# A change to a kernel

A Trainium2 kernel in raw Bass. Each change is traced through the code before it is run; then its result is given, and at the end why.

## The inputs

From the reference program:

~~~python
kernel_name = 'mk_prb_d1_jaxref_r4_513f70'
~~~

The reference program's inputs, by name, type and shape:

~~~text
L0_attn_x: float32 [1, 2048, 512]
L0_attn_slope_rate: float32 [16, 1, 1]
L0_attn_W_qkvu: float32 [2048, 512]
L0_attn_W_out: float32 [512, 512]
L0_ffn_w_router: float32 [512]
L0_ffn_wq: float32 [512, 2048]
L0_ffn_bq: float32 [2048]
L0_ffn_wk: float32 [512, 1024]
L0_ffn_bk: float32 [1024]
L0_ffn_wv: float32 [512, 1024]
L0_ffn_bv: float32 [1024]
L0_ffn_wo: float32 [2048, 512]
L0_ffn_w_gate: float32 [512, 2048]
L0_ffn_w_up: float32 [512, 2048]
L0_ffn_w_down: float32 [2048, 512]
L0_ffn_ln1_w: float32 [512]
L0_ffn_ln2_w: float32 [512]
~~~

## The kernel

This version passes the check below. Parts that the changes do not touch are left out, as marked.

~~~python
import concourse.bass as bass
from concourse import mybir
from contextlib import ExitStack
P = 128
N_TOK, DM = 2048, 512
NH, DH = 16, 32
NK = DM // P
GROUP = 256
G = N_TOK // GROUP
CH = GROUP // P
N_TILES = N_TOK // P
SEL = N_TOK // 8
NS = SEL // P
# ... lines 14 to 17 left out
LN_AHEAD = 5
NX = 3
NBASE = 6
def build(nc, x, WT, WoT, s_hid, s_row, s_head, w_router, wq, bq, wk, bk, wv, bv, wo, w_gate, w_up,
# ... lines 22 to 24 left out
    V, S, T, Q = nc.vector, nc.scalar, nc.tensor, nc.gpsimd
# ... lines 26 to 31 left out
    with ctx:
# ... lines 33 to 39 left out
        XX = sb("XX", [P, 2 * NX, DM])
        small = sb("small", [P, 200])
        taken = [0]
        def col(n):
# ... lines 44 to 53 stand in the diff
        chosen_b = sb("chosen_b", [P, N_TILES], bf16)
        tok2 = sb("tok2", [P, N_TILES, 2], bf16)
        idx_f = sb("idx_f", [P, 2 * NS])
        idx = sb("idx", [P, NS], i32)
        wr_b = sb("wr_b", [P, DM])
        fsmall = sb("fsmall", [P, 48])
        slots = sb("slots", [P, SEL], bf16)
        ca = ExitStack()
        Wh, Wl = (sb(n, [P, NK, 4 * DM], f32r, ca) for n in ("Wh", "Wl"))
        Woh, Wol = (sb(n, [P, NK, DM], f32r, ca) for n in ("Woh", "Wol"))
        xTh, xTl = (sb(n, [P, 2, NK, GROUP], f32r, ca) for n in ("xTh", "xTl"))
        KT, QT, UT = (sb(n, [P, 2, NK, GROUP], f32, ca) for n in ("KT", "QT", "UT"))
        VT = sb("VT", [P, 2, CH, DM], f32, ca)
        BASE = sb("BASE", [P, NBASE, DM], f32, ca)
        kh, kl = (sb(n, [P, NK, P], f32r, ca) for n in ("kh", "kl"))
        QBh, QBl = (sb(n, [P, 2, 4, P], f32r, ca) for n in ("QBh", "QBl"))
        qdec, uo, sq = (sb(n, [P, NK, P], f32, ca) for n in ("qdec", "uo", "sq"))
        uoh, uol = (sb(n, [P, NK, P], f32r, ca) for n in ("uoh", "uol"))
        kdec = sb("kdec", [P, DM], f32, ca)
        DEC = sb("DEC", [P, NH, P], f32, ca)
        QD = sb("QD", [P, NK, P], f32, ca)
        KD = sb("KD", [P, DM], f32, ca)
# ... lines 76 to 82 left out
        X, XN = XX[:, 0:NX, :], XX[:, NX:, :]
# ... lines 84 to 86 left out
        sb("weights_there", [P, NK * 5 * DM * 2], f32, cm)
# ... lines 88 to 96 left out
        raw = [sb(f"raw{i}", [P, 4, DM], f32, cb) for i in range(2)]
        whi = [sb(f"whi{i}", [P, 4, DM], f32r, cb) for i in range(3)]
        wlo = [sb(f"wlo{i}", [P, 4, DM], f32r, cb) for i in range(3)]
        QRh = sb("QRh", [P, FH, SEL], f32r, cb)
        tab = sb("tab", [P, NS * 2 * FD], f32, cb)
# ... lines 102 to 109 left out
        Vh, Vl = (sb(n, [P, NS, FKV * FD], f32r, cb) for n in ("Vh", "Vl"))
        ao = sb("ao", [P, NS, DM], f32, cb)
# ... lines 112 to 116 left out
        PTh, PTl = (sb(n, [P, 2, 3 * P], f32r, cb) for n in ("PTh", "PTl"))
        OTh, OTl = (sb(n, [P, 2, SEL], f32r, cb) for n in ("OTh", "OTl"))
        sg = sb("sg", [P, 2, 2 * SEL], f32, cb)
# ... lines 120 to 126 stand in the diff
            return lambda i: w.rearrange("(h p) n -> p h n", p=P)[:, 4 * i:4 * i + 4, :]
        source = {"K": wide(wk), "V": wide(wv), "Q": wide(wq), "O": tall(wo), "G": wide(w_gate), "U": wide(w_up),
                  "D": tall(w_down)}
        order = ["K0", "K1", "V0", "Q0", "V1", "Q1", "Q2", "O0", "Q3", "O1", "O2", "O3",
                 "G0", "U0", "G1", "U1", "D0", "G2", "U2", "D1", "G3", "U3", "D2", "D3"]
        block_of = {k: n for n, k in enumerate(order)}
# ... lines 133 to 144 left out
        split_after = {2: "Q3", 6: "O1", 7: "O2", 10: "O3", 12: "G0", 15: "U0"}
        B = [ctx.enter_context(nc.psum_tensor(f"bank{i}", [P, 512], f32)) for i in range(8)]
# ... lines 147 to 152 left out
        def sems(names):
            return [ctx.enter_context(nc.semaphore(n)) for n in names.split()]
        class Chain:
            def __init__(self, eng, done):
                self.eng, self.done, self.n = eng, done, 0
            def link(self, ins):
                self.n += 1
                ins.then_inc(self.done, 1)
                self.eng.wait_ge(self.done, self.n)
        x_in = sems("x_in_0 x_in_1 x_in_2")
        const_in, sbc_in, score_out = sems("const_in sbc_in score_out")
        w_raw = sems("w_raw_k w_raw_q w_raw_v w_raw_u w_raw_o")
        stored = sems("stored_even stored_odd")
        raw_in = sems("raw_in_even raw_in_odd")
        part_in, picked, scattered = sems("part_in picked scattered")
# ... lines 168 to 184 stand in the diff
        ot_ps, ot_hi, ot_lo, wo_ps, gate_ok = sems("ot_ps ot_hi ot_lo wo_ps gate_ok")
        ao_ok, g_ps, u_ps, sg_ok, mt_ok, mt_hi, mt_lo = sems("ao_ok g_ps u_ps sg_ok mt_ok mt_hi mt_lo")
        down_ps, delta_ok = sems("down_ps delta_ok")
        def last_use(b):
# ... lines 189 to 191 left out
            if k in "KVQ":
                return unit_ps, [u for u, (name, _) in enumerate(units) if name == order[b]][-1] + 1
# ... lines 194 to 201 left out
        def _(sp):
            def load_x(M):
                if M >= NX:
                    sp.wait_ge(base_ok, M - NX + 1)
                sp.dma_start(X[:, M % NX, :], x_t[M]).then_inc(x_in[M % NX], 16)
# ... lines 207 to 211 left out
            def store(N):
                sp.wait_ge(final_ok, N + 1)
# ... lines 214 to 216 left out
            for n, q in enumerate((1, 0, 2, 3)):
                sp.dma_start(raw_qkvu[n], WT_v[:, :, q * DM:(q + 1) * DM]).then_inc(w_raw[n], 16)
# ... lines 219 to 224 left out
            load_x(NX), load_x(NX + 1)
            for N in slots_of_chunks:
                M = N + LN_AHEAD
                if N >= 2:
                    store(N - 2)
                if M < N_TILES:
                    if M + 2 < N_TILES and M + 2 > NX + 1:
                        load_x(M + 2)
                    if M % 4 == 3:
                        sp.wait_ge(score_ok, M + 1)
                        sp.dma_start(scores_t[:, M - 3:M + 1], score_all[:, M - 3:M + 1],
                                     allow_slow_non_contiguous=True).then_inc(score_out, 16)
                if N == N_TILES - XT_AHEAD:
                    sp.wait_ge(score_out, 16 * N_TILES // 4)
                    sp.wait_ge(xt_ps, N_TILES), sp.wait_ge(base_ok, N_TILES)
# ... lines 240 to 259 left out
        def _(act):
            def weights_hi(n):
                act.wait_ge(w_raw[n], 16)
# ... lines 263 to 273 stand in the diff
                bank = xt_bank(M)
                S.activation(xTh[:, M // CH % 2, :, M % CH * P:(M % CH + 1) * P], tiles4(bank[:]), ACT.Copy)\
                    .then_inc(xt_hi, 1)
            def evacuate(tile):
# ... lines 278 to 280 left out
                if j == 0:
                    used = CH * max(g - 1, 0)
                    if name == "K":
                        act.wait_ge(w_lo, 1), act.wait_ge(k_lo, used), act.wait_ge(kt_ps, used), act.wait_ge(k_hi, used)
                    if name == "Q":
                        act.wait_ge(w_lo, 2), act.wait_ge(q_lo, 2 * used), act.wait_ge(q_dec, used)
# ... lines 287 to 293 left out
                else:
                    dst = {"K": KT, "Q": QT, "U": UT}[name][:, g % 2, 2 * j:2 * j + 2, :].rearrange("p k m -> p (k m)")
                S.activation(dst, B[2 + tile % 2][:], ACT.Silu if name in "KQ" else ACT.Copy).then_inc(proj_sb, 1)
            def k_high(N):
                act.wait_ge(proj_sb, NPROJ * (N // CH) + 2)
                act.wait_ge(s_ps, 2 * N), act.wait_ge(k_lo, N)
                cols = slice(N % CH * P, (N % CH + 1) * P)
                S.activation(kh[:], KT[:, N // CH % 2, :, cols], ACT.Copy).then_inc(k_hi, 1)
            def q_high(N, half):
                act.wait_ge(proj_sb, NPROJ * (N // CH) + 4), act.wait_ge(bm_ok, 1)
                act.wait_ge(s_ps, 2 * N + half), act.wait_ge(q_lo, 2 * N + half)
                cols = slice(N % CH * P, (N % CH + 1) * P)
                for r in range(4):
                    rows = slice(DH * r, DH * r + DH)
                    ins = S.activation(QBh[rows, :, r, :], QT[rows, N // CH % 2, 2 * half:2 * half + 2, cols], ACT.Copy)
                ins.then_inc(q_hi, 1)
            def count_marks(tiles):
                for n in tiles:
# ... lines 312 to 321 stand in the diff
                    S.activation(DEC[:, h, :], lag, ACT.Exp, scale=nshead[:, h:h + 1])
                if part:
                    for k in range(NK):
                        S.activation(QD[:, k, :], ahead, ACT.Exp, scale=nshid[:, k:k + 1])
                    S.activation(bdec, shid, ACT.Exp, scale=-float(P))
                    S.activation(KD[:], KD[:], ACT.Exp, scale=age).then_inc(decays_ok, 1)
            def block_hi(b):
                act.wait_ge(raw_in[b % 2], 16 * (b // 2 + 1))
# ... lines 330 to 345 stand in the diff
                    evacuate(tiles[0])
                count_marks(rank_in.get((N, 0), ()))
# ... lines 348 to 354 stand in the diff
                    xt_high(N + XT_AHEAD)
                    decay_tables(0)
# ... lines 357 to 365 stand in the diff
                if 0 <= N < N_TILES - 1:
                    k_high(N + 1)
                    q_high(N + 1, 0)
# ... lines 369 to 379 left out
                if N >= 0:
                    act.wait_ge(uo_ok, N + 1)
                    act.wait_ge(rms_ps, N)
                    S.activation(sq[:], tiles4(B[4][:]), ACT.Square).then_inc(sq_ok, 1)
                    act.wait_ge(out_ps, N), act.wait_ge(uo_lo, N)
# ... lines 385 to 392 stand in the diff
                    act.wait_ge(unit_ps, len(units))
                else:
                    act.wait_ge(kt_ps, N_TILES - 1), act.wait_ge(k_lo, N_TILES)
                    act.wait_ge(q_lo, 2 * N_TILES)
                for k in range(NK):
                    act.wait_ge(ht_ps, NK // 2 * n + k // 2 + 1)
                    ins = S.activation(HTh[:, k, :], B[k // 2][:, (k % 2) * SEL:(k % 2 + 1) * SEL], ACT.Copy,
                                       scale=ln12[:, n, k:k + 1])
                    if k % 2:
                        ins.then_inc(ht_hi, 1)
            def unit_bias(u):
# ... lines 404 to 409 left out
                for i in range(2):
                    head = 4 * int(k[1]) + 2 * p + i + (FKV if k[0] == "Q" else 0)
                    ins = S.activation(qb[:, u % 2, i, :], B[u % 2][:, i * SEL:(i + 1) * SEL], ACT.Identity,
                                       bias=bqk[:, head:head + 1])
                ins.then_inc(unit_b, 1)
            def unit_dst(u, part):
                k, p = units[u]
                i = int(k[1])
                if k[0] == "V":
                    return (Vh, Vl)[part][:, p, i * DM:(i + 1) * DM]
                dst = ((KRh, KRl) if k[0] == "K" else (QRh, QRl))[part]
                return dst[:, 4 * i + 2 * p:4 * i + 2 * p + 2, :].rearrange("p h m -> p (h m)")
# ... lines 422 to 432 stand in the diff
                unit_bias(u)
                if u:
                    unit_high(u - 1)
# ... lines 436 to 438 left out
            S.activation(gate, sel_score, ACT.Exp, scale=-1.0).then_inc(gate_ok, 1)
            for h in range(STEPS):
                p, g = h - PT_AT, h - PV_AT
                if 0 <= p < FH:
# ... lines 443 to 445 left out
                    S.activation(PTh[:, p % 2, :], B[4][:, 0:3 * P], ACT.Copy).then_inc(pt_hi, 1)
                for u in units_of_step.get(h - 1, ()):
                    unit_high(u)
                if h < FH:
# ... lines 450 to 452 left out
                    for t, cols in ((0, slice(0, P)), (1, slice(P, 3 * P))):
                        ins = S.activation(PR[:, h % 2, cols], SM[:, h % 2, cols], ACT.Exp, scale=float(FD) ** -0.5,
                                           bias=ntop[:, h % 2, t:t + 1], accum_out=psum_[:, h % 2, t:t + 1])
                    ins.then_inc(exp_ok, 1)
                if 0 <= g < FH:
# ... lines 458 to 460 left out
                    S.activation(OTh[:, g % 2, :], B[5][:, 0:SEL], ACT.Copy).then_inc(ot_hi, 1)
                for u in units_of_step.get(h, ()):
# ... lines 463 to 470 stand in the diff
            block_hi(14)
            hidden_high(1)
            for j in range(4):
                for p in range(2):
# ... lines 475 to 478 left out
                    S.activation(sg[:, m % 2, :], B[m % 2][:], ACT.Silu).then_inc(sg_ok, 1)
                block_hi(block_of[f"G{j}"] + 3) if block_of[f"G{j}"] + 3 < len(order) else None
                for p in range(2):
                    m = 2 * j + p
                    act.wait_ge(mt_ok, m + 1)
                    S.activation(QRh[:, 2 * m:2 * m + 2, :].rearrange("p h m -> p (h m)"), staged[:, m % 2, :],
                                 ACT.Copy).then_inc(mt_hi, 1)
                for b in range(block_of[f"G{j}"] + 4, (block_of[f"G{j + 1}"] if j < 3 else len(order)) + 3):
                    if b < len(order):
                        block_hi(b)
# ... lines 489 to 507 stand in the diff
                                ALU.mult).then_inc(xn_ok, 1)
            def router(M):
                dve.wait_ge(const_in, 64), dve.wait_ge(xn_ok, M + 1)
                V.tensor_tensor_reduce(out=kv_new[:].rearrange("p k m -> p (k m)"), in0=XN[:, M % NX, :], in1=wr_b[:],
                                       scale=1.0, scalar=0.0, op0=ALU.mult, op1=ALU.add,
                                       accum_out=score_all[:, M:M + 1]).then_inc(score_ok, 1)
            def xt_low(M):
                at = slice(M % CH * P, (M % CH + 1) * P)
# ... lines 516 to 518 left out
            def weights_lo(n):
                dve.wait_ge(w_hi, n + 1)
                q = (1, 0, 2, 3, 0)[n]
                dst, hi, src = (Wl[:, :, q * DM:(q + 1) * DM], Wh[:, :, q * DM:(q + 1) * DM], raw_qkvu[n]) \
                    if n < 4 else (Wol[:], Woh[:], raw_wo)
                V.tensor_tensor(dst, src, hi.bitcast(f32), ALU.subtract).then_inc(w_lo, 1)
            def compare(tiles):
                for n in tiles:
                    me = score_all[:, n:n + 1]
                    marks = above_me[n % 2]
                    if n == 0:
                        dve.wait_ge(sbc_in, 16), dve.wait_ge(score_ok, N_TILES)
# ... lines 531 to 536 left out
                    V.scalar_tensor_tensor(out=ties[:, n * P:(n + 1) * P], in0=s_bc[:, n * P:(n + 1) * P], scalar=me,
                                           in1=below[:], op0=ALU.is_equal, op1=ALU.mult,
                                           accum_out=n_eq[:, n:n + 1]).then_inc(tied, 1)
            def choose_tokens():
                dve.wait_ge(counted, N_TILES), dve.wait_ge(tied, N_TILES)
                ch.link(V.tensor_tensor(rank, n_ge, n_eq, ALU.add))
                V.tensor_scalar(chosen, rank, float(SEL), None, ALU.is_lt)
                V.tensor_scalar(chosen_b[:], rank, float(SEL), None, ALU.is_lt).then_inc(rank_ok, 1)
            def place_tokens():
                dve.wait_ge(cnt_ps, 1), dve.wait_ge(rank_ok, 1)
                ch.link(V.tensor_copy(n_gt, B[5][:, N_TILES:2 * N_TILES]))
                ch.link(V.tensor_tensor_scan(before, n_gt, n_ge, 0.0, ALU.add, ALU.bypass))
                ch.link(V.tensor_tensor(before, before, n_gt, ALU.subtract))
                ch.link(V.tensor_tensor(place, B[5][:, 0:N_TILES], before, ALU.add))
                ch.link(V.tensor_scalar(n_eq, chosen, -float(N_TOK), float(N_TOK), ALU.mult, ALU.add))
                ch.link(V.tensor_tensor(place, place, n_eq, ALU.add))
# ... lines 553 to 555 left out
            def token_indices():
                dve.wait_ge(idx_ps, 1)
                ch.link(V.tensor_copy(idx_f[:], B[5][:, 0:2 * NS]))
                for t in range(NS):
                    ins = V.scalar_tensor_tensor(out=idx[:, t:t + 1], in0=idx_f[:, 2 * t + 1:2 * t + 2],
                                                 scalar=float(P), in1=idx_f[:, 2 * t:2 * t + 1], op0=ALU.mult,
                                                 op1=ALU.add)
                ins.then_inc(idx_ok, 1)
            def q_low(N, half):
                dve.wait_ge(q_hi, 2 * N + half + 1), dve.wait_ge(s_ps, 2 * N + half)
                cols = slice(N % CH * P, (N % CH + 1) * P)
                for r in range(4):
                    rows = slice(DH * r, DH * r + DH)
# ... lines 569 to 571 left out
            def mask(N, half):
                dve.wait_ge(s_ps, 2 * N + half + 1), dve.wait_ge(pv_ps, N), dve.wait_ge(dec_ok, 1)
                for b in range(2):
                    heads = slice(8 * half + 4 * b, 8 * half + 4 * b + 4)
                    V.tensor_tensor(A[:, heads, :], tiles4(score_bank(N, half, b)[:]), DEC[:, heads, :], ALU.mult)\
                        .then_inc(masked, 1)
            def state_part(N):
                dve.wait_ge(kv_ps, N + 1), dve.wait_ge(bm_ok, 1)
                dve.wait_ge(score_ok, min(N + LN_AHEAD + 1, N_TILES)), dve.wait_ge(state_ok, N)
# ... lines 581 to 588 stand in the diff
            for M in range(CH):
                ln_stats(M)
            for M in range(CH):
# ... lines 592 to 599 left out
            V.tensor_scalar(nshead, shead, -1.0, None, ALU.mult)
            V.tensor_scalar(nshid, shid, -1.0, None, ALU.mult).then_inc(slopes_ok, 1)
            dve.wait_ge(iota_ok, 3)
            V.tensor_scalar(lag, lag, 0.0, None, ALU.max).then_inc(lag_ok, 1)
            for M in range(NX):
                router(M)
                dve.wait_ge(score_ok, M + 1)
            ch.link(V.memset(BM[:], 0.0))
# ... lines 608 to 613 left out
            for N in slots_of_chunks:
                M = N + LN_AHEAD
# ... lines 616 to 623 left out
                if 0 <= N < N_TILES - 1:
                    dve.wait_ge(kt_ps, N + 1), dve.wait_ge(kv_ps, N)
                    V.tensor_tensor(kdec[:], B[5][:], KD[:], ALU.mult).then_inc(k_dec, 1)
# ... lines 627 to 633 left out
                if M < N_TILES:
# ... lines 635 to 637 left out
                    if N < 0:
                        dve.wait_ge(score_ok, M + 1)
# ... lines 640 to 652 left out
                if N == -1:
                    dve.wait_ge(decays_ok, 1), dve.wait_ge(masks_ok, 3)
                    V.tensor_tensor(DEC[:], DEC[:], tri[:].unsqueeze(1).to_broadcast([P, NH, P]), ALU.mult)\
                        .then_inc(dec_ok, 1)
                compare(rank_in.get((N, 2), ()))
                if N >= 0:
                    at = slice(N % CH * P, (N % CH + 1) * P)
                    dve.wait_ge(pv_ps, N + 1), dve.wait_ge(uo_hi, N), dve.wait_ge(uo_lo, N)
                    V.tensor_tensor(uo[:], tiles4(B[4][:]), UT[:, N // CH % 2, :, at], ALU.mult).then_inc(uo_ok, 1)
            dve.wait_ge(picked, 16 * 2 * NS)
            def normed(n, src):
# ... lines 664 to 672 stand in the diff
            def hidden_low(n):
                for k in range(NK):
                    dve.wait_ge(ht_hi, NK // 2 * n + k // 2 + 1)
                    V.scalar_tensor_tensor(out=HTl[:, k, :], in0=B[k // 2][:, (k % 2) * SEL:(k % 2 + 1) * SEL],
                                           scalar=ln12[:, n, k:k + 1], in1=HTh[:, k, :].bitcast(f32), op0=ALU.mult,
                                           op1=ALU.subtract).then_inc(ht_lo, 1)
            def low_of(dst, src, high, done):
                V.tensor_tensor(dst, src, high.bitcast(f32), ALU.subtract).then_inc(done, 1)
            for t in range(NS):
                ins = V.bn_stats(stats[:, t, :], xs[:, t, :])
# ... lines 683 to 691 stand in the diff
            ch.link(ins)
            normed(0, xsn)
            final(N_TILES - 1)
            hidden_low(0)
            dve.wait_ge(final_ok, N_TILES), dve.wait_ge(stored[0], 8 * N_TILES), dve.wait_ge(stored[1], 8 * N_TILES)
            for t in range(NS):
                ch.link(V.tensor_tensor_reduce(out=ao[:, t, :], in0=xsn[:, t, :], in1=wr_b[:], scale=1.0, scalar=0.0,
                                               op0=ALU.mult, op1=ALU.add, accum_out=sel_score[:, t:t + 1]))
            dve.wait_ge(tab_ps, 1)
            V.tensor_copy(CS[:].rearrange("p a m -> p (a m)"), B[2][:]).then_inc(cs_ok, 1)
            def stage(u):
# ... lines 703 to 705 left out
                if k[0] == "V":
                    dve.wait_ge(unit_ps, u + 1), dve.wait_ge(part_in, 16 * 5)
                    i = int(k[1])
                    V.tensor_tensor(staged[:, u % 2, :], B[u % 2][:], bvb[:, i * DM:(i + 1) * DM], ALU.add)\
# ... lines 710 to 715 left out
                V.tensor_tensor(rope1[:], both, CS[:, 0, :].unsqueeze(1).to_broadcast([P, 2, SEL]), ALU.mult)
                for a, b in ((0, half), (half, 0)):
                    ins = V.tensor_tensor(rope2[a:a + half], both[b:b + half],
                                          CS[b:b + half, 1, :].unsqueeze(1).to_broadcast([half, 2, SEL]), ALU.mult)
                ch.link(ins)
                V.tensor_tensor(staged[:, u % 2, :].rearrange("p (a m) -> p a m", a=2), rope1[:], rope2[:],
                                ALU.add).then_inc(staged_ok, 1)
            def unit_low(u):
# ... lines 724 to 726 left out
                if k[0] == "V":
                    low_of(Vl[:, p, i * DM:(i + 1) * DM], staged[:, u % 2, :], Vh[:, p, i * DM:(i + 1) * DM], unit_lo)
                else:
                    hi, lo = (KRh, KRl) if k[0] == "K" else (QRh, QRl)
                    heads = slice(4 * i + 2 * p, 4 * i + 2 * p + 2)
# ... lines 732 to 739 left out
            for h in range(STEPS):
                if h < FH:
# ... lines 742 to 744 left out
                    for t, cols in ((0, slice(0, P)), (1, slice(P, 3 * P))):
                        ins = V.tensor_tensor_reduce(out=SM[:, h % 2, cols], in0=B[2 + h % 2][:, cols], in1=causal[:, cols],
                                                     scale=1.0, scalar=-3.0e38, op0=ALU.add, op1=ALU.max,
# ... lines 748 to 778 left out
            ch.link(V.reciprocal(gate, gate))
            dve.wait_ge(wo_ps, FH)
            for t in range(NS):
                ins = V.tensor_tensor(xs[:, t, :], xsn[:, t, :], B[6 + t][:], ALU.add)
            ch.link(ins)
            normed(1, xs)
            hidden_low(1)
            for j in range(4):
                for p in range(2):
# ... lines 788 to 791 left out
                    V.tensor_tensor(staged[:, m % 2, :], sg[:, m % 2, :], B[2 + m % 2][:], ALU.mult)\
# ... lines 793 to 799 left out
            for t in range(NS):
                ins = V.tensor_tensor(ao[:, t, :], B[6 + t][:], ao[:, t, :], ALU.add)
            ch.link(ins)
            for t in range(NS):
                V.tensor_scalar(hs[:, t, :], ao[:, t, :], gate[:, t:t + 1], None, ALU.mult).then_inc(delta_ok, 1)
        @block.gpsimd
        def _(pool):
            Q.iota(lag, pattern=[[1, P]], base=0, channel_multiplier=-1, allow_small_or_imprecise_dtypes=True)\
                .then_inc(iota_ok, 1)
            Q.iota(ahead, pattern=[[1, P]], base=1, channel_multiplier=0, allow_small_or_imprecise_dtypes=True)\
                .then_inc(iota_ok, 1)
            Q.iota(age, pattern=[[0, 1]], base=1 - P, channel_multiplier=1, allow_small_or_imprecise_dtypes=True)\
                .then_inc(iota_ok, 1)
            Q.memset(ident[:], 0.0).then_inc(pool_chain, 1)
            Q.memset(tri[:], 1.0).then_inc(pool_chain, 1)
            Q.memset(below[:], 1.0).then_inc(pool_chain, 1)
            Q.memset(above[:], 1.0).then_inc(pool_chain, 1)
            Q.memset(ones_sq[:], 1.0)
            pool.wait_ge(pool_chain, 4)
            Q.affine_select(out=ident[:], in_=ident[:], compare_op=ALU.not_equal, fill=1.0, base=0,
                            pattern=[[-1, P]], channel_multiplier=1).then_inc(masks_ok, 1)
            Q.affine_select(out=tri[:], in_=tri[:], compare_op=ALU.is_ge, fill=0.0, base=0,
                            pattern=[[1, P]], channel_multiplier=-1).then_inc(masks_ok, 1)
            Q.affine_select(out=below[:], in_=below[:], compare_op=ALU.is_gt, fill=0.0, base=0,
                            pattern=[[-1, P]], channel_multiplier=1).then_inc(masks_ok, 1)
            Q.affine_select(out=above[:], in_=above[:], compare_op=ALU.is_gt, fill=0.0, base=0,
                            pattern=[[1, P]], channel_multiplier=-1)
            Q.iota(slots[:], pattern=[[1, SEL]], base=0, channel_multiplier=0, allow_small_or_imprecise_dtypes=True)
            Q.iota(tok2[:, :, 0], pattern=[[0, N_TILES]], base=0, channel_multiplier=1,
# ... lines 829 to 834 stand in the diff
                    pool.wait_ge(stored[M % 2], 16 * ((M - NBASE) // 2 + 1))
                elif M == NBASE - 1:
                    pool.wait_ge(decays_ok, 1)
                Q.tensor_tensor(BASE[:, M % NBASE, :], X[:, M % NX, :], XN[:, M % NX, :], ALU.add)\
                    .then_inc(base_ok, 1)
            def weights_lo(n):
                pool.wait_ge(w_hi, n + 1)
                Q.tensor_tensor(Wl[:, :, n * DM:(n + 1) * DM], raw_qkvu[n], Wh[:, :, n * DM:(n + 1) * DM].bitcast(f32),
                                ALU.subtract).then_inc(w_lo_pool, 1)
            def q_decayed(N):
                pool.wait_ge(inter_ps, N), pool.wait_ge(decays_ok, 1), pool.wait_ge(proj_sb, NPROJ * (N // CH) + 4)
                Q.tensor_tensor(qdec[:], QT[:, N // CH % 2, :, N % CH * P:(N % CH + 1) * P], QD[:], ALU.mult)\
                    .then_inc(q_dec, 1)
            def state_decayed(N):
                pool.wait_ge(state_ok, N), pool.wait_ge(bm_ok, 1)
                Q.tensor_tensor(state_dec[:], state[:], bdec.unsqueeze(2).to_broadcast([P, NK, P]), ALU.mult)\
                    .then_inc(state_dk, 1)
            def new_state(N):
                pool.wait_ge(kv_masked, N + 1), pool.wait_ge(state_dk, N + 1)
                Q.tensor_tensor(state[:], kv_new[:], state_dec[:], ALU.add).then_inc(state_ok, 1)
            def k_low(N):
                pool.wait_ge(k_hi, N + 1)
                Q.tensor_tensor(kl[:], KT[:, N // CH % 2, :, N % CH * P:(N % CH + 1) * P], kh[:].bitcast(f32),
                                ALU.subtract).then_inc(k_lo, 1)
            def uo_low(N):
                pool.wait_ge(uo_hi, N + 1), pool.wait_ge(out_ps, N)
                Q.tensor_tensor(uol[:], uo[:], uoh[:].bitcast(f32), ALU.subtract).then_inc(uo_lo, 1)
            def gather():
                pool.wait_ge(idx_ok, 1)
                for t in range(NS):
                    for dst, src in ((xs[:, t, :], x), (tab[:, t * 2 * FD:(t + 1) * 2 * FD], rope)):
                        Q.indirect_dma_start(out=dst, out_offset=None, in_=src,
                                             in_offset=bass.IndirectOffsetOnAxis(ap=idx[:, t:t + 1], axis=0))\
                            .then_inc(picked, 16)
            def block_lo(b):
                pool.wait_ge(fw_hi, b + 1)
# ... lines 871 to 879 stand in the diff
                if N >= 1:
                    uo_low(N - 1)
                if N >= 0 and N < N_TILES - 1:
                    q_decayed(N + 1)
                if -1 <= N < N_TILES - 1:
# ... lines 885 to 890 stand in the diff
                    new_state(N)
                if -1 <= N < N_TILES - 1:
                    state_decayed(N + 1)
                if N == N_TILES - 1:
# ... lines 895 to 900 stand in the diff
            for blk in (0, 2):
                Q.affine_select(out=causal[:, blk * P:(blk + 1) * P], in_=causal[:, blk * P:(blk + 1) * P],
                                compare_op=ALU.is_ge, fill=-1.0e38, base=0, pattern=[[-1, P]], channel_multiplier=1)\
# ... lines 904 to 909 stand in the diff
                                     in_=hs[:, t, :], in_offset=None, compute_op=ALU.add).then_inc(scattered, 16)
            pool.wait_ge(scattered, 16 * NS)
        @block.tensor
        def _(pe):
            def split_matmuls(dst, lhs, rhs, first, last):
                (lh, ll), (rh, rl) = lhs, rhs
                T.matmul(dst, lh, rh, start=first, stop=False)
                T.matmul(dst, lh, rl, start=False, stop=False)
                return T.matmul(dst, ll, rh, start=False, stop=last)
            def transposed(M):
                pe.wait_ge(xn_ok, M + 1), pe.wait_ge(masks_ok, 1)
                if M >= 2:
                    pe.wait_ge(xt_lo, M), pe.wait_ge(k_dec, max(M - XT_AHEAD + 1, 0))
                for k in range(NK):
                    ins = T.transpose(xt_bank(M)[:, k * P:(k + 1) * P], XN[:, M % NX, k * P:(k + 1) * P], ident[:])
# ... lines 925 to 927 left out
            def project(tile, beside=nothing):
                g, i = tile // NPROJ, tile % NPROJ
                name, j = "KQVU"[i // 2], i % 2
                lo = {"Q": 0, "K": DM, "V": 2 * DM, "U": 3 * DM}[name]
                if i == 0:
                    pe.wait_ge(xt_lo, CH * (g + 1))
                if g == 0 and j == 0:
                    if name in "KQ":
                        pe.wait_ge(w_lo, 1 + i // 2)
# ... lines 937 to 942 left out
                for step in range(steps):
                    if name == "V":
                        k, n = step // 3, step % 3
                        xt, w = ((xTh, Wh), (xTh, Wl), (xTl, Wh))[n]
                        ins = T.matmul(bank[:], xt[:, g % 2, k, j * P:(j + 1) * P], w[:, k, lo:lo + DM],
                                       start=step == 0, stop=step == steps - 1)
                    else:
                        for m in (2 * step, 2 * step + 1):
                            half, k, n = m // steps, m % steps // 3, m % 3
                            cols = slice(lo + (2 * j + half) * P, lo + (2 * j + half + 1) * P)
                            w, xt = ((Wh, xTh), (Wh, xTl), (Wl, xTh))[n]
                            ins = T.matmul(bank[:, half * GROUP:(half + 1) * GROUP], w[:, k, cols], xt[:, g % 2, k, :],
# ... lines 955 to 969 left out
                ins.then_inc(s_ps, 1)
            def rms(N, step):
                if step == 2:
# ... lines 973 to 983 stand in the diff
                ins.then_inc(out_ps, 1)
            def inside(N, step):
                if step == 2:
                    pe.wait_ge(masked, 4 * N + 4)
                if step % 3 == 2:
                    j = step // 3
                    for r in range(4):
                        h = 4 * j + r
                        ins = T.matmul(B[4][DH * r:DH * r + DH, j * P:(j + 1) * P],
# ... lines 993 to 998 left out
            for N in slots_of_chunks:
# ... lines 1000 to 1016 left out
                if N < N_TILES - 1:
                    pe.wait_ge(xt_lo, min(N + XT_AHEAD, N_TILES))
                    for k in range(NK):
                        ins = T.transpose(B[5][:, k * P:(k + 1) * P], KT[:, buf, k, N % CH * P:(N % CH + 1) * P],
# ... lines 1021 to 1024 left out
                for j in range(NK):
                    ins = T.matmul(B[4][:, j * P:(j + 1) * P], state[:, j, :], qdec[:, j, :], start=j == 0,
# ... lines 1027 to 1065 left out
            def hidden_transposed(n):
                pe.wait_ge(hs_ok, n + 1)
                pe.wait_ge(masked, 4 * N_TILES)
                if n == 0:
                    pe.wait_ge(final_ok, N_TILES)
                for k in range(NK):
# ... lines 1072 to 1074 left out
                    if k % 2:
                        ins.then_inc(ht_ps, 1)
# ... lines 1077 to 1100 left out
            pe.wait_ge(picked, 16 * 2 * NS), pe.wait_ge(masked, 4 * N_TILES)
# ... lines 1102 to 1106 left out
            ins.then_inc(tab_ps, 1)
# ... lines 1108 to 1163 left out
            def down(j):
# ... lines 1165 to 1167 left out
                if j == 0:
                    pe.wait_ge(hs_ok, 2), pe.wait_ge(ao_ok, 1)
# ... lines 1170 to 1210 left out
~~~

## The check

Each version is built for the chip and then run in the instruction-level simulator with its race detector on. The run must end, and the outputs must be finite and agree with the reference within bounds. A version can fail by a data race, a semaphore race, a deadlock, NaN or inf, wrong values, a read of memory that it has not written, or a refusal by the build. The simulator fills memory that was never written with NaN and refuses most reads of bytes that still belong to an earlier tile.

## Change 1, to the kernel above

~~~diff
--- before.py
+++ after.py
@@ -44,10 +44,11 @@
             taken[0] += n
             assert taken[0] <= 200
             return small[:, taken[0] - n:taken[0]]
-        rstd, sd_ln = col(NX), col(NX)
+        rstd, var_eps = col(NX), col(NX)
         shid, nshid, bdec = col(NK), col(NK), col(NK)
         shead, nshead = col(NH), col(NH)
-        age, eps_ln, eps_rms, ones1, sd_o, r_o = (col(1) for _ in range(6))
+        age, eps_rms, mean1, ms_o, r_o = (col(1) for _ in range(5))
+        minus_half = col(NX)
         score_all, n_ge, n_gt, n_eq, rank, chosen, place, before = (col(N_TILES) for _ in range(8))
         stats = sb("stats", [P, NX, 6])
         mv = sb("mv", [P, NX, 2])
@@ -120,7 +121,7 @@
         cb.close()
         hs, xsn, xs = XX[:, 0:NS, :], XX[:, NS:2 * NS, :], XX[:, 2 * NS:, :]
         top, ntop, psum_, pinv = (fsmall[:, 4 * n:4 * n + 4].rearrange("p (a b) -> p a b", a=2) for n in range(4))
-        sel_score, gate, sumsq, sd_s, r_s = (fsmall[:, 16 + 2 * n:18 + 2 * n] for n in range(5))
+        sel_score, gate, sumsq, ms_s, r_s = (fsmall[:, 16 + 2 * n:18 + 2 * n] for n in range(5))
         def wide(w):
             return lambda i: w.rearrange("(k p) n -> p k n", p=P)[:, :, i * DM:(i + 1) * DM]
         def tall(w):
@@ -168,17 +169,17 @@
         consts, slopes_ok, iota_ok, masks_ok, tok_ok, lag_ok = sems("consts slopes_ok iota_ok masks_ok tok_ok lag_ok")
         decays_ok, dec_ok, bm_ok, causal_ok = sems("decays_ok dec_ok bm_ok causal_ok")
         w_hi, w_lo, w_lo_pool = sems("w_hi w_lo w_lo_pool")
-        var_ok, sd_ln_ok, xn_ok, score_ok, base_ok = sems("var_ok sd_ln_ok xn_ok score_ok base_ok")
+        var_ok, rstd_ok, xn_ok, score_ok, base_ok = sems("var_ok rstd_ok xn_ok score_ok base_ok")
         xt_ps, xt_hi, xt_lo, proj_ps, proj_sb = sems("xt_ps xt_hi xt_lo proj_ps proj_sb")
         k_hi, q_hi, k_lo, q_lo, q_dec, kt_ps, k_dec = sems("k_hi q_hi k_lo q_lo q_dec kt_ps k_dec")
         s_ps, masked, inter_ps, kv_ps, kv_masked, pv_ps = sems("s_ps masked inter_ps kv_ps kv_masked pv_ps")
         state_dk, state_ok, uo_ok, sq_ok, uo_hi, uo_lo = sems("state_dk state_ok uo_ok sq_ok uo_hi uo_lo")
-        rms_ps, sd_o_ok, out_ps, final_ok = sems("rms_ps sd_o_ok out_ps final_ok")
+        rms_ps, ms_o_ok, r_o_ok, out_ps, final_ok = sems("rms_ps ms_o_ok r_o_ok out_ps final_ok")
         compared, tied, counted = sems("compared tied counted")
         rank_ok, cnt_ps, oh_ok, idx_ps, idx_ok = sems("rank_ok cnt_ps oh_ok idx_ps idx_ok")
         dve_chain, pool_chain = sems("dve_chain pool_chain")
         fw_hi, fw_lo = sems("fw_hi fw_lo")
-        var_s_ok, sd_s_ok, hs_ok, ht_ps, tab_ps = sems("var_s_ok sd_s_ok hs_ok ht_ps tab_ps")
+        var_s_ok, r_s_ok, hs_ok, ht_ps, tab_ps = sems("var_s_ok r_s_ok hs_ok ht_ps tab_ps")
         cs_ok, ht_hi, ht_lo = sems("cs_ok ht_hi ht_lo")
         unit_ps, unit_b, staged_ok, unit_hi, unit_lo = sems("unit_ps unit_b staged_ok unit_hi unit_lo")
         sc_ps, sm_ok, exp_ok, pn_ok, pt_ps, pt_hi, pt_lo = sems("sc_ps sm_ok exp_ok pn_ok pt_ps pt_hi pt_lo")
@@ -263,11 +264,6 @@
                 q = (1, 0, 2, 3, 0)[n]
                 dst, src = (Wh[:, :, q * DM:(q + 1) * DM], raw_qkvu[n]) if n < 4 else (Woh[:], raw_wo)
                 S.activation(dst, src, ACT.Copy).then_inc(w_hi, 1)
-            def ln_sd(first, count):
-                act.wait_ge(var_ok, first + count), act.wait_ge(consts, 1)
-                s = first % NX
-                S.activation(sd_ln[:, s:s + count], mv[:, s:s + count, 1], ACT.Sqrt, bias=eps_ln)\
-                    .then_inc(sd_ln_ok, count)
             def xt_high(M):
                 act.wait_ge(xt_ps, M + 1)
                 act.wait_ge(proj_ps, NPROJ * max(M // CH - 1, 0))
@@ -312,10 +308,9 @@
                     act.wait_ge(compared, n + 1)
                     S.activation(above_me[n % 2], above_me[n % 2], ACT.Copy, accum_out=n_ge[:, n:n + 1])\
                         .then_inc(counted, 1)
-            def rms_sd(N):
-                act.wait_ge(rms_ps, N + 1)
-                act.wait_ge(final_ok, N)
-                S.activation(sd_o, B[7][:, 0:1], ACT.Sqrt, scale=1.0 / DM, bias=eps_rms).then_inc(sd_o_ok, 1)
+            def mean_square(N):
+                act.wait_ge(rms_ps, N + 1), act.wait_ge(r_o_ok, N)
+                S.activation(ms_o, B[7][:, 0:1], ACT.Identity, bias=eps_rms).then_inc(ms_o_ok, 1)
             def decay_tables(part):
                 act.wait_ge(iota_ok, 3), act.wait_ge(lag_ok, 1), act.wait_ge(slopes_ok, 1)
                 for h in range(part * NH // 2, (part + 1) * NH // 2):
@@ -330,16 +325,13 @@
                 act.wait_ge(*last_use(b - 3))
                 S.activation(whi[b % 3][:], raw[b % 2][:], ACT.Copy).then_inc(fw_hi, 1)
             act.wait_ge(consts, 1)
-            S.activation(sd_ln[:, NX - 1:NX], eps_ln, ACT.Sqrt)
-            ln_sd(0, CH)
+            S.activation(ms_o, eps_rms, ACT.Silu)
             xt_high(0)
             xt_high(1)
             weights_hi(0)
-            ln_sd(CH, 1)
             weights_hi(1)
             for N in slots_of_chunks:
                 tiles = proj_tiles(N)
-                M = N + LN_AHEAD
                 if N >= 0:
                     q_high(N, 1)
                 if tiles:
@@ -348,7 +340,6 @@
                 if N == -2:
                     weights_hi(2)
                 if N == -1:
-                    ln_sd(M, 1)
                     k_high(0)
                     q_high(0, 0)
                     evacuate(tiles[1])
@@ -357,9 +348,7 @@
                     evacuate(tiles[2])
                     decay_tables(1)
                 if N >= 1:
-                    rms_sd(N - 1)
-                if M < N_TILES and N != -1:
-                    ln_sd(M, 1)
+                    mean_square(N - 1)
                 if tiles and N != -1:
                     evacuate(tiles[1])
                 count_marks(rank_in.get((N, 1), ()))
@@ -385,8 +374,6 @@
                     S.activation(uoh[:], uo[:], ACT.Copy).then_inc(uo_hi, 1)
                 if tiles:
                     evacuate(tiles[3])
-            def norm_sd(n, func_input, scale, bias):
-                S.activation(sd_s, func_input, ACT.Sqrt, scale=scale, bias=bias).then_inc(sd_s_ok, 1)
             def hidden_high(n):
                 act.wait_ge(part_in, 16 * 5)
                 if n:
@@ -422,11 +409,7 @@
             def unit_high(u):
                 act.wait_ge(staged_ok, u + 1)
                 S.activation(unit_dst(u, 0), staged[:, u % 2, :], ACT.Copy).then_inc(unit_hi, 1)
-            act.wait_ge(var_s_ok, 1)
-            norm_sd(0, mv[:, 0:NS, 1], 1.0, eps_ln)
-            rms_sd(N_TILES - 1)
-            act.wait_ge(var_s_ok, 2)
-            norm_sd(1, sumsq, 1.0 / DM, eps_rms)
+            mean_square(N_TILES - 1)
             hidden_high(0)
             block_hi(2)
             for u in range(before_heads):
@@ -463,8 +446,6 @@
                     unit_bias(u)
                 if h in split_after:
                     block_hi(block_of[split_after[h]])
-            act.wait_ge(var_s_ok, 3)
-            norm_sd(2, sumsq, 1.0 / DM, eps_rms)
             for t in range(NS):
                 ins = S.activation(ao[:, t, :], B[6 + t][:], ACT.Copy)
             ins.then_inc(ao_ok, 1)
@@ -489,19 +470,19 @@
         @block.vector
         def _(dve):
             ch = Chain(dve, dve_chain)
-            V.memset(eps_ln, 1e-5)
-            V.memset(ones1, 1.0)
+            V.memset(minus_half, -0.5)
+            V.memset(mean1, 1.0 / DM)
             V.memset(eps_rms, 1e-6).then_inc(consts, 1)
             def ln_stats(M):
                 s = M % NX
                 dve.wait_ge(x_in[s], 16 * (M // NX + 1))
-                dve.wait_ge(xn_ok, max(M - NX + 1, 0))
+                dve.wait_ge(xn_ok, max(M - NX + 1, 0)), dve.wait_ge(rstd_ok, max(M - NX + 1, 0))
                 ch.link(V.bn_stats(stats[:, s, :], X[:, s, :]))
-                V.bn_aggr(mv[:, s, :], stats[:, s, :]).then_inc(var_ok, 1)
+                ch.link(V.bn_aggr(mv[:, s, :], stats[:, s, :]))
+                V.tensor_scalar(var_eps[:, s:s + 1], mv[:, s, 1:2], 1e-5, None, ALU.add).then_inc(var_ok, 1)
             def ln_norm(M):
                 s = M % NX
-                dve.wait_ge(sd_ln_ok, M + 1)
-                ch.link(V.reciprocal(rstd[:, s:s + 1], sd_ln[:, s:s + 1]))
+                dve.wait_ge(rstd_ok, M + 1)
                 if M >= NX:
                     dve.wait_ge(xt_ps, M - NX + 1), dve.wait_ge(base_ok, M - NX + 1)
                 V.tensor_scalar(XN[:, s, :], X[:, s, :], mv[:, s, 0:1], rstd[:, s:s + 1], ALU.subtract,
@@ -581,8 +562,7 @@
                 V.tensor_tensor(kv_new[:], tiles4(B[6][:]), BM[:].unsqueeze(1).to_broadcast([P, NK, P]), ALU.mult)\
                     .then_inc(kv_masked, 1)
             def final(N):
-                dve.wait_ge(out_ps, N + 1), dve.wait_ge(sd_o_ok, N + 1)
-                ch.link(V.reciprocal(r_o, sd_o))
+                dve.wait_ge(out_ps, N + 1), dve.wait_ge(r_o_ok, N + 1)
                 dve.wait_ge(base_ok, N + 1)
                 V.scalar_tensor_tensor(out=BASE[:, N % NBASE, :], in0=B[7][:], scalar=r_o, in1=BASE[:, N % NBASE, :],
                                        op0=ALU.mult, op1=ALU.add).then_inc(final_ok, 1)
@@ -664,9 +644,9 @@
                 for t in range(NS):
                     ins = V.tensor_tensor_reduce(out=hs[:, t, :], in0=src[:, t, :], in1=src[:, t, :], scale=1.0,
                                                  scalar=0.0, op0=ALU.mult, op1=ALU.add, accum_out=sumsq[:, t:t + 1])
-                ins.then_inc(var_s_ok, 1)
-                dve.wait_ge(sd_s_ok, n + 2)
-                ch.link(V.reciprocal(r_s, sd_s))
+                ch.link(ins)
+                V.tensor_scalar(ms_s, sumsq, 1.0 / DM, 1e-6, ALU.mult, ALU.add).then_inc(var_s_ok, 1)
+                dve.wait_ge(r_s_ok, n + 2)
                 for t in range(NS):
                     ins = V.tensor_scalar(hs[:, t, :], src[:, t, :], r_s[:, t:t + 1], None, ALU.mult)
                 ins.then_inc(hs_ok, 1)
@@ -683,9 +663,9 @@
             ch.link(ins)
             for t in range(NS):
                 ins = V.bn_aggr(mv[:, t, :], stats[:, t, :])
-            ins.then_inc(var_s_ok, 1)
-            dve.wait_ge(sd_s_ok, 1)
-            ch.link(V.reciprocal(r_s, sd_s))
+            ch.link(ins)
+            V.tensor_scalar(ms_s, mv[:, 0:NS, 1], 1e-5, None, ALU.add).then_inc(var_s_ok, 1)
+            dve.wait_ge(r_s_ok, 1)
             for t in range(NS):
                 ins = V.tensor_scalar(xsn[:, t, :], xs[:, t, :], mv[:, t, 0:1], r_s[:, t:t + 1], ALU.subtract,
                                       ALU.mult)
@@ -829,6 +809,16 @@
                    allow_small_or_imprecise_dtypes=True)
             Q.iota(tok2[:, :, 1], pattern=[[1, N_TILES]], base=0, channel_multiplier=0,
                    allow_small_or_imprecise_dtypes=True).then_inc(tok_ok, 1)
+            def ln_rstd(first, count):
+                pool.wait_ge(var_ok, first + count), pool.wait_ge(xn_ok, max(first + count - NX, 0))
+                s = slice(first % NX, first % NX + count)
+                Q.tensor_tensor(rstd[:, s], var_eps[:, s], minus_half[:, 0:count], ALU.pow).then_inc(rstd_ok, count)
+            def out_rms(N):
+                pool.wait_ge(ms_o_ok, N + 1), pool.wait_ge(final_ok, N)
+                Q.tensor_tensor(r_o, ms_o, minus_half[:, 0:1], ALU.pow).then_inc(r_o_ok, 1)
+            def rows_rms(n):
+                pool.wait_ge(var_s_ok, n + 1), pool.wait_ge(hs_ok, max(n - 1, 0))
+                Q.tensor_tensor(r_s, ms_s, minus_half[:, 0:NS], ALU.pow).then_inc(r_s_ok, 1)
             def base(M):
                 pool.wait_ge(xn_ok, M + 1)
                 if M >= NBASE:
@@ -871,9 +861,14 @@
                 pool.wait_ge(*last_use(b - 3))
                 Q.tensor_tensor(wlo[b % 3][:], raw[b % 2][:], whi[b % 3][:].bitcast(f32), ALU.subtract)\
                     .then_inc(fw_lo, 1)
+            pool.wait_ge(consts, 1)
+            ln_rstd(0, CH)
             base(0)
             base(1)
+            ln_rstd(CH, 1)
             for N in slots_of_chunks:
+                if N + LN_AHEAD < N_TILES:
+                    ln_rstd(N + LN_AHEAD, 1)
                 if N == -2:
                     weights_lo(2)
                     weights_lo(3)
@@ -885,6 +880,8 @@
                     k_low(N + 1)
                 if N == -1:
                     q_decayed(0)
+                if N >= 1:
+                    out_rms(N - 1)
                 if N + XT_AHEAD < N_TILES:
                     base(N + XT_AHEAD)
                 if N >= 0 and N < N_TILES - 1:
@@ -895,6 +892,9 @@
                     block_lo(0)
                     gather()
             uo_low(N_TILES - 1)
+            rows_rms(0)
+            out_rms(N_TILES - 1)
+            rows_rms(1)
             block_lo(1)
             Q.memset(causal[:], 0.0).then_inc(causal_ok, 1)
             pool.wait_ge(causal_ok, 1)
@@ -904,6 +904,8 @@
                     .then_inc(causal_ok, 1)
             for b in range(2, len(order)):
                 block_lo(b)
+                if b == block_of["G0"] + 1:
+                    rows_rms(2)
             for t in range(NS):
                 pool.wait_ge(delta_ok, t + 1)
                 Q.indirect_dma_start(out=out, out_offset=bass.IndirectOffsetOnAxis(ap=idx[:, t:t + 1], axis=0),
@@ -973,11 +975,11 @@
                     pe.wait_ge(sq_ok, N + 1), pe.wait_ge(final_ok, N), pe.wait_ge(consts, 1)
                 if step % 3 == 2:
                     k = step // 3
-                    ins = T.matmul(B[7][:, 0:1], sq[:, k, :], ones1, start=k == 0, stop=k == NK - 1)
+                    ins = T.matmul(B[7][:, 0:1], sq[:, k, :], mean1, start=k == 0, stop=k == NK - 1)
                     if k == NK - 1:
                         ins.then_inc(rms_ps, 1)
             def project_out(N):
-                pe.wait_ge(uo_hi, N + 1), pe.wait_ge(uo_lo, N + 1), pe.wait_ge(sd_o_ok, N + 1), pe.wait_ge(w_lo, 3)
+                pe.wait_ge(uo_hi, N + 1), pe.wait_ge(uo_lo, N + 1), pe.wait_ge(ms_o_ok, N + 1), pe.wait_ge(w_lo, 3)
                 for k in range(NK):
                     ins = split_matmuls(B[7][:], (uoh[:, k, :], uol[:, k, :]), (Woh[:, k, :], Wol[:, k, :]),
                                         k == 0, k == NK - 1)
~~~

### Trace

1. The diff, hunk by hunk.
- Columns: `sd_ln`, `eps_ln`, `ones1`, `sd_o` go; `var_eps`, `mean1`, `ms_o`, `minus_half` come. In `fsmall`, `sd_s` becomes `ms_s`.
- Semaphores: `rstd_ok`, `ms_o_ok`, `r_o_ok`, `r_s_ok` replace `sd_ln_ok`, `sd_o_ok`, `sd_s_ok`.
- Scalar engine: `ln_sd`, `norm_sd` and all their calls go, with the waits on `var_ok` and `var_s_ok`; `rms_sd` becomes `mean_square` on `B[7]`; the warm-up uses Silu into `ms_o`.
- Vector engine: new memsets, `var_eps` and `ms_s` by `tensor_scalar`, reciprocals dropped.
- Pool: `ln_rstd`, `out_rms`, `rows_rms` by `ALU.pow`, with calls before, in and after the slot loop and in the block loop.
- Tensor engine: `mean1` in `rms`; `project_out` waits on `ms_o_ok`.

2. Columns. The printed `col` calls took 6+12+32+6+128 = 184. They now take 6+12+32+5+3+128 = 186, below the asserted 200 as far as printed calls go. Semaphores grow by one, from `sd_o_ok` to `ms_o_ok` plus `r_o_ok`.

3. Constants. `V.memset(minus_half, -0.5)`, `V.memset(mean1, 1.0 / DM)` and `V.memset(eps_rms, 1e-6).then_inc(consts, 1)` are on one queue, and the Trainium skill (PSUM page) calls the Vector queue strict FIFO. Pool has `pool.wait_ge(consts, 1)` before its first `ln_rstd`, and `rms` waits on `consts` in the tensor engine. 1/512 is exact, so `B[7][:, 0:1]` holds the mean, and Identity with `bias=eps_rms` gives mean plus 1e-6. The values match the old formula.

4. Pool operands. `rstd`, `var_eps`, `ms_o`, `r_o`, `r_s`, `ms_s` are all SBUF, so the rule against Pool touching PSUM holds; the PSUM read stays on the scalar engine. Widths: `ln_rstd(0, 2)` uses columns 0:2 against `minus_half[:, 0:2]`; `ln_rstd(2, 1)` uses 2:3; `rows_rms` uses 2 of 3. The Trainium skill does not say whether `pow` is taken by Pool's two-tensor instruction; nothing printed contradicts it.

5. Layer-norm slots. For M=0,1, `ln_stats` raises `var_ok` to 2 and `ln_rstd(0, 2)` raises `rstd_ok` to 2. M=2 gives 3. For M=3, slot 0: `ln_stats(3)` waits `xn_ok` 1 and `rstd_ok` 1, so `mv[0]` and `var_eps[0]` are free. `ln_rstd(3,1)` waits `var_ok` 4 and `xn_ok` 1, so `rstd[0]` was read by `ln_norm(0)`. For M=15 the numbers are 13, 13, then 16 and 13. `ch.link(V.bn_aggr(...))` orders `mv` before its read. Closed by those waits.

6. Output norm. `mean_square(N)` waits `rms_ps` N+1 and `r_o_ok` N, so `out_rms(N-1)` has read `ms_o`. `out_rms(N)` waits `ms_o_ok` N+1 and `final_ok` N, so `final(N-1)` has read `r_o`. `final(N)` waits `r_o_ok` N+1. The `final_ok` wait dropped from the scalar engine is still implied: `rms` has `pe.wait_ge(final_ok, N)` before `rms_ps`. Is the warm-up write to `ms_o` a danger? It has no reader, and the real write waits `rms_ps` 1, which follows the wait in `rms` on `sq_ok` 1, raised by a scalar activation issued after the warm-up.

7. Does Pool's order make a cycle? In slot N, Pool runs `ln_rstd(N+5)` first, and later `uo_low(N-1)`, `q_decayed(N+1)`, `k_low(N+1)`, `out_rms(N-1)`. One such cycle would need the vector engine to run `final(N-1)` ahead of work that these Pool calls wait for, such as `ln_stats(N+5)` or the masks feeding `s_ps`. Those calls are in left-out lines, so the order is not decided here.

8. The tail. Pool: `rows_rms(0)`, `out_rms(15)`, `rows_rms(1)`. Vector: row statistics raise `var_s_ok` to 1, wait `r_s_ok` 1, then `normed(0)` raises it to 2 and waits `r_s_ok` 2, then `final(15)`. `out_rms(15)` needs `ms_o_ok` 16 and `final_ok` 15, not `final(15)`, and this is the order in which the scalar engine ran the same three. `rows_rms(1)` overwrites `r_s` only after `var_s_ok` 2, which follows `ch.link(ins)` on the `xsn` writes; `rows_rms(2)` also has `hs_ok` 1. `rows_rms(2)` sits after `block_lo(13)`, whose `whi` comes from `block_hi` at step 15 (`15: "U0"`). No printed cycle.

9. Removed scalar-engine waits at the start of the second phase: `var_s_ok` 1 and 2. What followed was `hidden_high(0)`, which still has `act.wait_ge(ht_ps, ...)` before each write of `HTh`; `ht_ps` comes after `pe.wait_ge(hs_ok, n + 1)`. `block_hi(2)` comes after that. Closed.

10. Removed wait after the head loop: `act.wait_ge(var_s_ok, 3)`. The next instructions are `S.activation(ao[:, t, :], B[6 + t][:], ACT.Copy)` for t=0,1. What did that wait guard? `var_s_ok` reached 3 in `normed(1, xs)`, which the vector engine enters after `dve.wait_ge(wo_ps, FH)` and after `ch.link(ins)` on `V.tensor_tensor(xs[:, t, :], xsn[:, t, :], B[6 + t][:], ALU.add)`. So it carried two orders: output-projection matmuls into banks 6 and 7 finished, and the vector reads of those banks finished.

11. Does another wait cover them? The hunk prints a contiguous stretch: `unit_bias(u)`, `if h in split_after:`, `block_hi(...)`, then the `ao` copies, with nothing hidden between. In the loop's last trips the scalar engine writes `OTh` for g = FH-1 with `.then_inc(ot_hi, 1)`. The matmuls for that head consume `OTh` and therefore run after this increment, while the scalar queue simply goes on to the copies. Could a late `block_hi` stand in? The highest key is 15 and its block is U0, number 13, waiting on the last use of block 10, which is O2; the last projection block is O3, number 11. Block 14 is taken only after the copies. Neither is a wait for the last projection ahead of the copies.

12. So the copies read `B[6]` and `B[7]` while the tensor engine may be accumulating there, and beside the vector engine's read for `xs`. The Trainium skill's PSUM page says any two different engines on one bank and quadrant at once collide, reads against reads included. No semaphore orders either pair. The later `ao_ok` only orders its waiters after the copy.

13. Weighing. Steps 2 to 6, 8 and 9 close; step 7 stays open on left-out lines. Step 10's missing order does not depend on any hidden line: an unordered PSUM read against the final projection matmuls, which a race detector should report before any value comparison. Partial sums in `ao` would also be possible on a chip. The forecast is a data race on banks 6 and 7 at the `ao` copies.

Verdict before the run: it fails with a data race (chance of passing: 4 in 100).

### Result

The version failed with a data race.

~~~text
PsumBankConflict: PSUM bank conflict (core 0): Activation READ(bank6) and the earlier PE WRITE(bank6) both use PSUM bank 6, partitions 0-31, and nothing orders them: the earlier instruction is PE instruction #3005 and engine Activation is only synchronized with PE instructions through #3002.
Prior Instruction I-7253 :  PE Matmult out=[dt.float32@bank6_set:[[512, 128], [1, 512]]] in=[dt.float32r@whi2_set+1024:[[2048, 128], [1, 512]], dt.float32r@OTl_set:[[512, 128], [1, 128]]] start_tensor_calc=False stop_tensor_calc=False tile_size=(128, 128) tile_position=(0, 0) 
Current Instruction I-1316 : ACT Activation out=[dt.float32@ao_set:[[1024, 128], [1, 512]]] in=[dt.float32@bank6_set:[[512, 128], [1, 512]], 0, 1, 0] func=ActivationFunctionType.Copy 
~~~

## Trying a fix

Steps 10 to 12 found this: the `ao` copy is the bank 6 READ, ordered only through PE #3002, not the `OTl_set` matmul #3005. Restoring `act.wait_ge(var_s_ok, 3)` orders those copies after both the projection and the vector reads; waiting on `wo_ps` would cover only the former.

~~~diff
--- before.py
+++ after.py
@@ -447,4 +447,5 @@
                 if h in split_after:
                     block_hi(block_of[split_after[h]])
+            act.wait_ge(var_s_ok, 3)
             for t in range(NS):
                 ins = S.activation(ao[:, t, :], B[6 + t][:], ACT.Copy)
~~~

The third `var_s_ok` increment follows `wo_ps` at FH and the linked `xs` additions, so both banks are free for the copies. It precedes the vector wait on `r_s_ok` 3, and `block_hi(13)` is issued before the new wait, so no printed cycle appears. The semaphore and column counts stay unchanged. A later fault hidden behind this stop, or wrong values from `pow`, remains possible but unlikely. Chance of passing: 90 in 100.

The patched version passed the check.

The run confirms the restored wait: the reported conflict is gone and no later fault shows, though the patched version was not run on a chip. The patch cures the fault and keeps the whole move to `ALU.pow` on Pool. The copies now wait also for the row sums and for `ms_s`, as they waited for the row sums before the change. No other printed place needs mending.

## Why change 1 failed

The rule is the one that step 12 takes from the PSUM page: two different engines' accesses to one bank and quadrant must be ordered. Before the change, the deleted wait ahead of `norm_sd(2, ...)` protected the `ao` copies on the same queue. By that page a run on a chip could go wrong too: a collision, if the accesses overlap in time, raises an error and can return wrong data, and an early read can also take partial sums.

The trace in hindsight. The forecast was right, by the real cause. Step 10 decided it by asking what the deleted `var_s_ok` wait guarded, and step 11 excluded `block_hi` as a substitute. Both hold.

Step 7 rested on left-out lines and stayed open; the patched version keeps the same Pool order and ends, so there is no deadlock in the simulator. It also keeps `ALU.pow`, which settles step 4's doubt for the build and the simulator. Step 12's second pair, the vector read of the same banks, is not named by the message; the restored wait orders it as well.

To carry over. When a computation moves to another engine and its block is deleted, list everything the deleted wait ordered for later instructions on the old engine, above all the next PSUM read of banks another engine writes or reads.
